# A change to a kernel

A Trainium2 kernel in Tile for eight cores. Each change is traced through the code before it is run; then its result is given, and at the end why.

## The inputs

From the reference program:

~~~python
kernel_name = 'mk_prb_d1_jaxref_r8_5c60a5'
~~~

The reference program's inputs, by name, type and shape, before any split over the cores:

~~~text
L0_attn_x: bfloat16 [16, 256, 128]
L0_attn_Wq: bfloat16 [128, 128]
L0_attn_bq: bfloat16 [128]
L0_attn_Wk: bfloat16 [128, 128]
L0_attn_bk: bfloat16 [128]
L0_attn_Wv: bfloat16 [128, 128]
L0_attn_bv: bfloat16 [128]
L0_attn_Wo: bfloat16 [128, 128]
L0_attn_bo: bfloat16 [128]
L0_attn_R: bfloat16 [8, 8]
L0_ffn_router_w: bfloat16 [8, 128]
L0_ffn_w1: bfloat16 [8, 512, 128]
L0_ffn_b1: bfloat16 [8, 512]
L0_ffn_w2: bfloat16 [8, 128, 512]
L0_ffn_b2: bfloat16 [8, 128]
~~~

## The kernel

This version passes the check below.

~~~python
import math
import concourse.bass as bass
from concourse import mybir
BF = mybir.dt.bfloat16
F32 = mybir.dt.float32
AF = mybir.ActivationFunctionType
ALU = mybir.AluOpType
AX = mybir.AxisListType
E, NT, C = 8, 4, 128
def input_shard_spec():
    return {"L0_attn_x": (("core_a", "core_b", "hbm"), None, None)}
def kernel(tc, ins, outs):
    nc = tc.nc
    x = ins["L0_attn_x"]
    Wq, Wk, Wv, Wo = (ins["L0_attn_W" + s] for s in "qkvo")
    bq, bk, bv, bo = (ins["L0_attn_b" + s] for s in "qkvo")
    R = ins["L0_attn_R"]
    rw = ins["L0_ffn_router_w"]
    w1, b1, w2, b2 = (ins["L0_ffn_" + s] for s in ("w1", "b1", "w2", "b2"))
    out = outs[0]
    with tc.sbuf_pool(name="const", bufs=1) as cp, tc.sbuf_pool(name="work", bufs=1) as wp, \
            tc.sbuf_pool(name="hp", bufs=8) as hp, \
            tc.psum_pool(name="tp", bufs=2) as tpp, tc.psum_pool(name="mm", bufs=4) as mmp, \
            tc.psum_pool(name="yp", bufs=2) as yp:
        x_sb = cp.tile([128, NT, C], BF, name="x_sb")
        nc.sync.dma_start(out=x_sb[:].rearrange("p (b j) c -> p b j c", b=2), in_=x[:, :, :].rearrange("b (p j) c -> p b j c", j=2))
        rw_sb = cp.tile([E, C], BF, name="rw_sb")
        nc.sync.dma_start(out=rw_sb[:], in_=rw[:, :])
        wn = {}
        for nm, w in (("q", Wq), ("k", Wk), ("v", Wv), ("o", Wo)):
            wn[nm] = cp.tile([128, 128], BF, name="wn" + nm)
            nc.scalar.dma_start(out=wn[nm][:], in_=w[:, :])
        w1n = cp.tile([128, E, 4, C], BF, name="w1n")
        w2n = cp.tile([128, E, 512], BF, name="w2n")
        for i in range(0, E, 2):
            nc.sync.dma_start(out=w1n[:, i:i + 2, :, :], in_=w1[i:i + 2, :, :].rearrange("e (p j) c -> p e j c", j=4))
            nc.sync.dma_start(out=w2n[:, i:i + 2, :], in_=w2[i:i + 2, :, :].rearrange("e c f -> c e f"))
        Rrep = cp.tile([128, 8], BF, name="Rrep")
        for h in range(16):
            nc.gpsimd.dma_start(out=Rrep[h * 8:(h + 1) * 8, :], in_=R[:, :]) if h == 0 else None
        bqk = cp.tile([128, 2], BF, name="bqk")
        nc.gpsimd.dma_start(out=bqk[:, 0:1], in_=bq[:].rearrange("(p o) -> p o", o=1))
        nc.gpsimd.dma_start(out=bqk[:, 1:2], in_=bk[:].rearrange("(p o) -> p o", o=1))
        bvo = cp.tile([1, 2, C], BF, name="bvo")
        nc.gpsimd.dma_start(out=bvo[:, 0, :], in_=bv[:].rearrange("(o c) -> o c", o=1))
        nc.gpsimd.dma_start(out=bvo[:, 1, :], in_=bo[:].rearrange("(o c) -> o c", o=1))
        b1b = cp.tile([128, E, 4], BF, name="b1b")
        nc.gpsimd.dma_start(out=b1b[:], in_=b1[:, :].rearrange("e (p j) -> p e j", j=4))
        b2_sb = cp.tile([E, C], BF, name="b2_sb")
        nc.gpsimd.dma_start(out=b2_sb[:], in_=b2[:, :])
        ones = cp.tile([128, 128], BF, name="ones")
        nc.vector.memset(ones[:], 1.0)
        eps = cp.tile([128, 1], F32, name="eps")
        nc.vector.memset(eps[:], 1e-5)
        eps8 = cp.tile([128, 1], F32, name="eps8")
        nc.vector.memset(eps8[:], 1e-8)
        ident = cp.tile([128, 128], BF, name="ident")
        nc.gpsimd.affine_select(out=ident[:], in_=ones[:], compare_op=ALU.is_equal, fill=0.0, base=0, pattern=[[-1, 128]], channel_multiplier=1)
        bd = cp.tile([128, 16, 8], BF, name="bd")
        nc.gpsimd.affine_select(out=bd[:], in_=ones[:].rearrange("p (h m) -> p h m", m=8), compare_op=ALU.is_ge, fill=0.0, base=0, pattern=[[-8, 16], [0, 8]], channel_multiplier=1)
        nc.gpsimd.affine_select(out=bd[:], in_=bd[:], compare_op=ALU.is_ge, fill=0.0, base=7, pattern=[[8, 16], [0, 8]], channel_multiplier=-1)
        bdf = bd[:].rearrange("p h m -> p (h m)")
        bdneg = cp.tile([128, 128], BF, name="bdneg")
        nc.vector.tensor_scalar(bdneg[:], bdf, -0.5, None, ALU.mult)
        iota8 = cp.tile([128, NT, E], F32, name="iota8")
        nc.gpsimd.iota(iota8[:], pattern=[[0, NT], [1, E]], base=0, channel_multiplier=0, allow_small_or_imprecise_dtypes=True)
        sel8 = cp.tile([8, 16, 8], BF, name="sel8")
        nc.vector.tensor_copy(sel8[:], ident[0:8, 0:8].rearrange("p (o m) -> p o m", o=1).broadcast_to([8, 16, 8]))
        rr_ps = mmp.tile([128, 512], F32, name="rr_ps", tag="mm")
        nc.tensor.matmul(rr_ps[:, 0:8], lhsT=sel8[:].rearrange("p h m -> p (h m)"), rhs=Rrep[0:8, :], start=True, stop=True)
        rr = cp.tile([128, 8], BF, name="rr")
        nc.vector.tensor_copy(rr[:], rr_ps[:, 0:8])
        bdr = cp.tile([128, 16, 8], BF, name="bdr")
        nc.vector.tensor_mul(bdr[:], bd[:], rr[:].rearrange("p (o m) -> p o m", o=1).broadcast_to([128, 16, 8]))
        bdrf = bdr[:].rearrange("p h m -> p (h m)")
        b1f = cp.tile([128, E, 4], F32, name="b1f")
        nc.gpsimd.tensor_copy(b1f[:], b1b[:])
        bqkf = cp.tile([128, 2], F32, name="bqkf")
        nc.gpsimd.tensor_copy(bqkf[:], bqk[:])
        st = wp.tile([128, NT, 6], F32, name="st")
        mv = wp.tile([128, NT, 2], F32, name="mv")
        for t in range(NT):
            nc.vector.bn_stats(st[:, t, :], x_sb[:, t, :])
            nc.vector.bn_aggr(mv[:, t, :], st[:, t, :])
        rstd = wp.tile([128, NT, 1], F32, name="rstd")
        sd = wp.tile([128, NT, 1], F32, name="sd")
        nc.scalar.activation(sd[:], mv[:, :, 1:2], AF.Sqrt, bias=eps[:])
        nc.vector.reciprocal(rstd[:], sd[:])
        xn = wp.tile([128, NT, C], BF, name="xn")
        for t in range(NT):
            nc.vector.tensor_scalar(xn[:, t, :], x_sb[:, t, :], mv[:, t, 0:1], rstd[:, t, :], ALU.subtract, ALU.mult)
        def transposes(srcs, dst, eng):
            n = len(srcs)
            ps = tpp.tile([128, 1024], BF, name="tps", tag="tp")
            for i, s in enumerate(srcs):
                nc.tensor.transpose(ps[:, i * 128:(i + 1) * 128], s, ident[:])
            (nc.vector.tensor_copy if eng == "v" else nc.scalar.copy)(dst, ps[:, 0:n * 128])
        xT = wp.tile([128, 512], BF, name="xT")
        xnT = wp.tile([128, 512], BF, name="xnT")
        wT = cp.tile([128, 4, 128], BF, name="wT")
        transposes([x_sb[:, t, :] for t in range(NT)], xT[:], "s")
        transposes([wn[k][:] for k in "qkvo"], wT[:].rearrange("p a b -> p (a b)"), "s")
        transposes([xn[:, t, :] for t in range(NT)], xnT[:], "v")
        rwT = cp.tile([128, 8], BF, name="rwT")
        rps = tpp.tile([128, 1024], BF, name="rps", tag="tp")
        nc.tensor.transpose(rps[:, 0:8], rw_sb[:], ident[0:8, 0:8])
        nc.vector.tensor_copy(rwT[:], rps[:, 0:8])
        lg = mmp.tile([128, 512], F32, name="lg", tag="mm")
        for t in range(NT):
            nc.tensor.matmul(lg[:, t * 8:t * 8 + 8], lhsT=xT[:, t * 128:(t + 1) * 128], rhs=rwT[:], start=True, stop=True)
        nc.tensor.matmul(lg[:, 32:40], lhsT=ones[:], rhs=rwT[:], start=True, stop=True)
        sS = wp.tile([128, E], F32, name="sS")
        nc.vector.tensor_copy(sS[:], lg[:, 32:40])
        lo = wp.tile([128, NT, E], F32, name="lo")
        nc.vector.tensor_tensor(lo[:], sS[:].rearrange("p (o e) -> p o e", o=1).broadcast_to([128, NT, E]), mv[:, :, 0:1].broadcast_to([128, NT, E]), ALU.mult)
        nc.vector.tensor_tensor(lo[:], lg[:, 0:32].rearrange("p (t e) -> p t e", e=E), lo[:], ALU.subtract)
        nc.vector.tensor_tensor(lo[:], lo[:], rstd[:].broadcast_to([128, NT, E]), ALU.mult)
        top = wp.tile([128, NT, 8], F32, name="top")
        tix = wp.tile([128, NT, 8], mybir.dt.uint32, name="tix")
        for t in range(NT):
            nc.vector.max(top[:, t, :], lo[:, t, :])
            nc.vector.max_index(tix[:, t, :], top[:, t, :], lo[:, t, :])
        tif = wp.tile([128, NT, 2], F32, name="tif")
        nc.vector.tensor_copy(tif[:], tix[:, :, 0:2])
        pe_ = wp.tile([128, NT, E], F32, name="pe_")
        nc.vector.tensor_tensor(pe_[:], lo[:], top[:, :, 0:1].broadcast_to([128, NT, E]), ALU.subtract)
        nc.scalar.activation(pe_[:], pe_[:], AF.Exp)
        ssum = wp.tile([128, NT], F32, name="ssum")
        nc.vector.reduce_sum(ssum[:], pe_[:], AX.X)
        msk = wp.tile([128, NT, E], F32, name="msk")
        msk2 = wp.tile([128, NT, E], F32, name="msk2")
        nc.vector.tensor_tensor(msk[:], iota8[:], tif[:, :, 0:1].broadcast_to([128, NT, E]), ALU.is_equal)
        nc.vector.tensor_tensor(msk2[:], iota8[:], tif[:, :, 1:2].broadcast_to([128, NT, E]), ALU.is_equal)
        nc.vector.tensor_tensor(msk[:], msk[:], msk2[:], ALU.add)
        nc.vector.tensor_tensor(pe_[:], pe_[:], msk[:], ALU.mult)
        den = wp.tile([128, NT, 1], F32, name="den")
        nc.vector.reduce_sum(den[:].rearrange("p t o -> p (t o)"), pe_[:], AX.X)
        nc.vector.scalar_tensor_tensor(den[:].rearrange("p t o -> p (t o)"), ssum[:], 1e-9, den[:].rearrange("p t o -> p (t o)"), ALU.mult, ALU.add)
        nc.vector.reciprocal(den[:], den[:])
        gate = wp.tile([128, NT, E], F32, name="gate")
        nc.vector.tensor_tensor(gate[:], pe_[:], den[:].broadcast_to([128, NT, E]), ALU.mult)
        gateb = wp.tile([128, NT, E], BF, name="gateb")
        nc.vector.tensor_copy(gateb[:], gate[:])
        gps = tpp.tile([128, 1024], BF, name="gps", tag="tp")
        for t in range(NT):
            nc.tensor.transpose(gps[0:8, t * 128:(t + 1) * 128], gateb[:, t, :], ident[:])
        gT = wp.tile([E, 512], BF, name="gT")
        nc.vector.tensor_copy(gT[:], gps[0:8, 0:512])
        isq = 1.0 / math.sqrt(8.0)
        qk = {}
        for i, nm in enumerate("qk"):
            ps = mmp.tile([128, 512], F32, name="ps" + nm, tag="mm")
            nc.tensor.matmul(ps[:], lhsT=wT[:, i, :], rhs=xnT[:], start=True, stop=True)
            t1 = wp.tile([128, 512], BF, name="t1" + nm)
            nc.vector.tensor_scalar(t1[:], ps[:], bqkf[:, i:i + 1], isq, ALU.add, ALU.mult)
            t2 = wp.tile([128, 512], BF, name="t2" + nm)
            nc.vector.tensor_mul(t2[:], t1[:], t1[:])
            qk[nm] = (t1, t2)
        aq = mmp.tile([128, 512], F32, name="aq", tag="mm")
        nc.tensor.matmul(aq[:], lhsT=bdrf, rhs=qk["q"][0][:], start=True, stop=False)
        nc.tensor.matmul(aq[:], lhsT=bdneg[:], rhs=qk["q"][1][:], start=False, stop=True)
        qp = wp.tile([128, 512], BF, name="qp")
        nc.scalar.activation(qp[:], aq[:], AF.Exp)
        ak = mmp.tile([128, 512], F32, name="ak", tag="mm")
        for t in range(NT):
            sl = slice(t * 128, (t + 1) * 128)
            nc.tensor.matmul(ak[:, sl], lhsT=qk["k"][0][:, sl], rhs=bdrf, start=True, stop=False)
            nc.tensor.matmul(ak[:, sl], lhsT=qk["k"][1][:, sl], rhs=bdneg[:], start=False, stop=True)
        kp = wp.tile([128, 512], BF, name="kp")
        nc.scalar.activation(kp[:], ak[:], AF.Exp)
        vps = mmp.tile([128, 512], F32, name="vps", tag="mm")
        for t in range(NT):
            sl = slice(t * 128, (t + 1) * 128)
            nc.tensor.matmul(vps[:, sl], lhsT=ones[0:1, :], rhs=bvo[:, 0, :], start=True, stop=False)
            nc.tensor.matmul(vps[:, sl], lhsT=xnT[:, sl], rhs=wT[:, 2, :], start=False, stop=True)
        vv = wp.tile([128, 512], BF, name="vv")
        nc.scalar.copy(vv[:], vps[:])
        kvps = mmp.tile([128, 512], F32, name="kvps", tag="mm")
        for b in range(2):
            for j in range(2):
                sl = slice((b * 2 + j) * 128, (b * 2 + j + 1) * 128)
                nc.tensor.matmul(kvps[:, b * 128:(b + 1) * 128], lhsT=kp[:, sl], rhs=vv[:, sl], start=(j == 0), stop=(j == 1))
        kvb = wp.tile([128, 2, 128], BF, name="kvb")
        nc.vector.tensor_mul(kvb[:], kvps[:, 0:256].rearrange("p (b f) -> p b f", b=2), bdf.rearrange("p (o f) -> p o f", o=1).broadcast_to([128, 2, 128]))
        zps = mmp.tile([128, 512], F32, name="zps", tag="mm")
        nc.tensor.matmul(zps[:], lhsT=bdf, rhs=qp[:], start=True, stop=True)
        z = wp.tile([128, 512], F32, name="z")
        nc.scalar.activation(z[:], zps[:], AF.Identity, bias=eps8[:])
        ops = mmp.tile([128, 512], F32, name="ops", tag="mm")
        for b in range(2):
            nc.tensor.matmul(ops[:, b * 256:(b + 1) * 256], lhsT=kvb[:, b, :], rhs=qp[:, b * 256:(b + 1) * 256], start=True, stop=True)
        oT = wp.tile([128, 512], BF, name="oT")
        nc.vector.reciprocal(z[:], z[:])
        nc.vector.tensor_mul(oT[:], ops[:], z[:])
        base = mmp.tile([128, 512], F32, name="base", tag="mm")
        for t in range(NT):
            sl = slice(t * 128, (t + 1) * 128)
            nc.tensor.matmul(base[:, sl], lhsT=ident[:], rhs=x_sb[:, t, :], start=True, stop=False)
            nc.tensor.matmul(base[:, sl], lhsT=ones[0:1, :], rhs=bvo[:, 1, :], start=False, stop=False)
            nc.tensor.matmul(base[:, sl], lhsT=gT[:, sl], rhs=b2_sb[:], start=False, stop=False)
            nc.tensor.matmul(base[:, sl], lhsT=oT[:, sl], rhs=wT[:, 3, :], start=False, stop=True)
        acc = wp.tile([128, NT, C], F32, name="acc")
        nc.scalar.copy(acc[:].rearrange("p t c -> p (t c)"), base[:])
        mine = wp.tile([128, NT, C], BF, name="mine")
        for e in range(E):
            w1T = cp.tile([128, 4, 128], BF, name=f"w1T{e}")
            w2T = cp.tile([128, 4, 128], BF, name=f"w2T{e}")
            transposes([w1n[:, e, j, :] for j in range(4)], w1T[:].rearrange("p a b -> p (a b)"), "v")
            w2v = w2n[:, e, :].rearrange("c (p j) -> c j p", j=4)
            transposes([w2v[:, j, :] for j in range(4)], w2T[:].rearrange("p a b -> p (a b)"), "s")
            hs = []
            for j in range(4):
                ps = mmp.tile([128, 512], F32, name="hps", tag="mm")
                nc.tensor.matmul(ps[:], lhsT=w1T[:, j, :], rhs=xnT[:], start=True, stop=True)
                h = hp.tile([128, 512], BF, name="h", tag="h")
                if j != 3:
                    nc.scalar.activation(h[:], ps[:], AF.Relu, bias=b1f[:, e, j:j + 1])
                else:
                    nc.vector.tensor_scalar(h[:], ps[:], b1f[:, e, j:j + 1], 0.0, ALU.add, ALU.max)
                hs.append(h)
            y = yp.tile([128, 512], F32, name="y", tag="y")
            for t in range(NT):
                sl = slice(t * 128, (t + 1) * 128)
                for j in range(4):
                    nc.tensor.matmul(y[:, sl], lhsT=hs[j][:, sl], rhs=w2T[:, j, :], start=(j == 0), stop=(j == 3))
            for t in range(NT):
                dst = mine if e == E - 1 else acc
                nc.vector.scalar_tensor_tensor(dst[:, t, :], y[:, t * 128:(t + 1) * 128], gate[:, t, e:e + 1], acc[:, t, :], ALU.mult, ALU.add)
        every = wp.tile([128, 8, NT * C], BF, name="every")
        with tc.collective(replica_groups=[list(range(8))], shared_outs=[every[:]], sems=1) as cc:
            (recv,) = cc.sems
            inc = cc.remote_dma_broadcast_einops(every[:], mine[:].rearrange("p t c -> p (t c)"), remote_sem=recv, repeat="R p f -> S p R f")
            cc.wait_inc(recv, inc, acquire=[every[:]])
        nc.sync.dma_start(out=out[:, :, :].rearrange("(r b) (p j) c -> p (r b) (j c)", b=2, j=2), in_=every[:].rearrange("p r (b f) -> p (r b) f", b=2))
~~~

## The check

Each version is built for the chip and then run in the instruction-level simulator with its race detector on. The run must end, and the outputs must be finite and agree with the reference within bounds. A version can fail by a data race, a semaphore race, a deadlock, NaN or inf, wrong values, a read of memory that it has not written, or a refusal by the build. The simulator fills memory that was never written with NaN and refuses most reads of bytes that still belong to an earlier tile. Tile gives a tile its slot at its first write; tiles of one tag take their slots in the order in which the code first writes them, while other ready work may be reordered; a deadlock over slots is found when the kernel is built.

## Change 1, to the kernel above

~~~diff
--- before.py
+++ after.py
@@ -1,234 +1,313 @@
 import math
-import concourse.bass as bass
 from concourse import mybir
 BF = mybir.dt.bfloat16
 F32 = mybir.dt.float32
+U32 = mybir.dt.uint32
 AF = mybir.ActivationFunctionType
 ALU = mybir.AluOpType
 AX = mybir.AxisListType
+ET = mybir.EngineType
 E, NT, C = 8, 4, 128
+MESH = ("core_a", "core_b", "hbm")
+AG = "R p f -> S p R f"
 def input_shard_spec():
-    return {"L0_attn_x": (("core_a", "core_b", "hbm"), None, None)}
+    return {
+        "L0_attn_x": (MESH, None, None),
+        "L0_ffn_w1": (MESH, None, None),
+        "L0_ffn_b1": (MESH, None),
+        "L0_ffn_w2": (MESH, None, None),
+    }
 def kernel(tc, ins, outs):
     nc = tc.nc
+    with tc.sbuf_pool(name="const", bufs=1) as cp, tc.sbuf_pool(name="work", bufs=1) as wp, \
+            tc.sbuf_pool(name="hp", bufs=12) as hp, tc.sbuf_pool(name="tmpp", bufs=3) as tmpp, \
+            tc.psum_pool(name="at", bufs=2) as atp, tc.psum_pool(name="hq", bufs=4) as hqp, \
+            tc.psum_pool(name="yp", bufs=2) as yp:
+        with tc.manual_schedule(engines={ET.PE, ET.Activation, ET.DVE, ET.Pool, ET.SP}):
+            body(tc, nc, ins, outs, cp, wp, hp, tmpp, atp, hqp, yp)
+def body(tc, nc, ins, outs, cp, wp, hp, tmpp, atp, hqp, yp):
     x = ins["L0_attn_x"]
-    Wq, Wk, Wv, Wo = (ins["L0_attn_W" + s] for s in "qkvo")
+    W = [ins["L0_attn_W" + s] for s in "qkvo"]
     bq, bk, bv, bo = (ins["L0_attn_b" + s] for s in "qkvo")
     R = ins["L0_attn_R"]
     rw = ins["L0_ffn_router_w"]
     w1, b1, w2, b2 = (ins["L0_ffn_" + s] for s in ("w1", "b1", "w2", "b2"))
     out = outs[0]
-    with tc.sbuf_pool(name="const", bufs=1) as cp, tc.sbuf_pool(name="work", bufs=1) as wp, \
-            tc.sbuf_pool(name="hp", bufs=8) as hp, \
-            tc.psum_pool(name="tp", bufs=2) as tpp, tc.psum_pool(name="mm", bufs=4) as mmp, \
-            tc.psum_pool(name="yp", bufs=2) as yp:
-        x_sb = cp.tile([128, NT, C], BF, name="x_sb")
-        nc.sync.dma_start(out=x_sb[:].rearrange("p (b j) c -> p b j c", b=2), in_=x[:, :, :].rearrange("b (p j) c -> p b j c", j=2))
-        rw_sb = cp.tile([E, C], BF, name="rw_sb")
-        nc.sync.dma_start(out=rw_sb[:], in_=rw[:, :])
-        wn = {}
-        for nm, w in (("q", Wq), ("k", Wk), ("v", Wv), ("o", Wo)):
-            wn[nm] = cp.tile([128, 128], BF, name="wn" + nm)
-            nc.scalar.dma_start(out=wn[nm][:], in_=w[:, :])
-        w1n = cp.tile([128, E, 4, C], BF, name="w1n")
-        w2n = cp.tile([128, E, 512], BF, name="w2n")
-        for i in range(0, E, 2):
-            nc.sync.dma_start(out=w1n[:, i:i + 2, :, :], in_=w1[i:i + 2, :, :].rearrange("e (p j) c -> p e j c", j=4))
-            nc.sync.dma_start(out=w2n[:, i:i + 2, :], in_=w2[i:i + 2, :, :].rearrange("e c f -> c e f"))
-        Rrep = cp.tile([128, 8], BF, name="Rrep")
-        for h in range(16):
-            nc.gpsimd.dma_start(out=Rrep[h * 8:(h + 1) * 8, :], in_=R[:, :]) if h == 0 else None
-        bqk = cp.tile([128, 2], BF, name="bqk")
-        nc.gpsimd.dma_start(out=bqk[:, 0:1], in_=bq[:].rearrange("(p o) -> p o", o=1))
-        nc.gpsimd.dma_start(out=bqk[:, 1:2], in_=bk[:].rearrange("(p o) -> p o", o=1))
-        bvo = cp.tile([1, 2, C], BF, name="bvo")
-        nc.gpsimd.dma_start(out=bvo[:, 0, :], in_=bv[:].rearrange("(o c) -> o c", o=1))
-        nc.gpsimd.dma_start(out=bvo[:, 1, :], in_=bo[:].rearrange("(o c) -> o c", o=1))
-        b1b = cp.tile([128, E, 4], BF, name="b1b")
-        nc.gpsimd.dma_start(out=b1b[:], in_=b1[:, :].rearrange("e (p j) -> p e j", j=4))
-        b2_sb = cp.tile([E, C], BF, name="b2_sb")
-        nc.gpsimd.dma_start(out=b2_sb[:], in_=b2[:, :])
-        ones = cp.tile([128, 128], BF, name="ones")
-        nc.vector.memset(ones[:], 1.0)
-        eps = cp.tile([128, 1], F32, name="eps")
-        nc.vector.memset(eps[:], 1e-5)
-        eps8 = cp.tile([128, 1], F32, name="eps8")
-        nc.vector.memset(eps8[:], 1e-8)
-        ident = cp.tile([128, 128], BF, name="ident")
-        nc.gpsimd.affine_select(out=ident[:], in_=ones[:], compare_op=ALU.is_equal, fill=0.0, base=0, pattern=[[-1, 128]], channel_multiplier=1)
-        bd = cp.tile([128, 16, 8], BF, name="bd")
-        nc.gpsimd.affine_select(out=bd[:], in_=ones[:].rearrange("p (h m) -> p h m", m=8), compare_op=ALU.is_ge, fill=0.0, base=0, pattern=[[-8, 16], [0, 8]], channel_multiplier=1)
-        nc.gpsimd.affine_select(out=bd[:], in_=bd[:], compare_op=ALU.is_ge, fill=0.0, base=7, pattern=[[8, 16], [0, 8]], channel_multiplier=-1)
-        bdf = bd[:].rearrange("p h m -> p (h m)")
+    D = C - 1
+    x_sb = cp.tile([128, NT, C], BF, name="x_sb")
+    w1n = cp.tile([128, 4, C], BF, name="w1n")
+    w2n = cp.tile([128, 512], BF, name="w2n")
+    wn = cp.tile([128, 4, C], BF, name="wn")
+    b1n = cp.tile([128, 4], BF, name="b1n")
+    rw_sb = cp.tile([E, C], BF, name="rw_sb")
+    w1f = cp.tile([128, 4, C], BF, name="w1f")
+    wf = cp.tile([128, 3, C], BF, name="wf")
+    bG = cp.tile([128, C], BF, name="bG")
+    Rr = cp.tile([8, 8], BF, name="Rr")
+    nc.scalar.dma_start(out=w1n[:], in_=w1[0, :, :].rearrange("(p j) c -> p j c", j=4))
+    nc.sync.dma_start(out=x_sb[:].rearrange("p (b j) c -> p b j c", b=2), in_=x[:, :, :].rearrange("b (p j) c -> p b j c", j=2))
+    nc.scalar.dma_start(out=b1n[:], in_=b1[0, :].rearrange("(p j) -> p j", j=4))
+    nc.sync.dma_start(out=w2n[:], in_=w2[0, :, :])
+    nc.scalar.dma_start(out=wn[:, 0, :], in_=W[0][:, :])
+    nc.sync.dma_start(out=wn[:, 1, :], in_=W[1][:, :])
+    nc.sync.dma_start(out=wn[:, 2, :], in_=W[2][:, :])
+    nc.scalar.preload_act_table_set("natural_log_exp_and_others")
+    nc.sync.dma_start(out=rw_sb[:], in_=rw[:, :])
+    nc.sync.dma_start(out=Rr[:], in_=R[:, :])
+    nc.sync.dma_start(out=wn[:, 3, :], in_=W[3][:, :])
+    ones = cp.tile([128, 128], BF, name="ones")
+    nc.vector.memset(ones[:], 1.0)
+    ident = cp.tile([128, 128], BF, name="ident")
+    nc.gpsimd.affine_select(out=ident[:], in_=ones[:], compare_op=ALU.is_equal, fill=0.0, base=0, pattern=[[-1, 128]], channel_multiplier=1)
+    warm = cp.tile([128, 512], BF, name="warm")
+    nc.vector.memset(warm[:], 1.0)
+    eps = cp.tile([128, 1], F32, name="eps")
+    nc.vector.memset(eps[:], 1e-5)
+    eps8 = cp.tile([128, 1], F32, name="eps8")
+    nc.vector.memset(eps8[:], 1e-8)
+    xn = wp.tile([128, NT, C], BF, name="xn")
+    nc.vector.memset(xn[:, :, D:C], 1.0)
+    gateb = wp.tile([128, NT, C], BF, name="gateb")
+    nc.vector.memset(gateb[:], 0.0)
+    nc.vector.memset(gateb[:, :, 32:33], 1.0)
+    nc.vector.memset(bG[:], 0.0)
+    nc.sync.dma_start(out=bG[0:8, :], in_=b2[:, :])
+    nc.sync.dma_start(out=bG[32:33, :], in_=bo[:].rearrange("(o c) -> o c", o=1))
+    bd = cp.tile([128, 16, 8], BF, name="bd")
+    nc.gpsimd.affine_select(out=bd[:], in_=ones[:].rearrange("p (h m) -> p h m", m=8), compare_op=ALU.is_ge, fill=0.0, base=0, pattern=[[-8, 16], [0, 8]], channel_multiplier=1)
+    nc.gpsimd.affine_select(out=bd[:], in_=bd[:], compare_op=ALU.is_ge, fill=0.0, base=7, pattern=[[8, 16], [0, 8]], channel_multiplier=-1)
+    bdf = bd[:].rearrange("p h m -> p (h m)")
+    for k, bb in enumerate((bq, bk, bv)):
+        nc.gpsimd.dma_start(out=wf[:, k, D:C], in_=bb[:].rearrange("(p o) -> p o", o=1))
+    sel8 = cp.tile([8, 16, 8], BF, name="sel8")
+    nc.gpsimd.tensor_copy(sel8[:], ident[0:8, 0:8].rearrange("p (o m) -> p o m", o=1).broadcast_to([8, 16, 8]))
+    def warmup(n, cols=512):
+        ps = atp.tile([128, 512], F32, name="wps", tag="at")
+        for _ in range(n):
+            nc.tensor.matmul(ps[:, 0:cols], lhsT=ones[:], rhs=warm[:, 0:cols], start=True, stop=True)
+    warmup(5)
+    def tr(ps, srcs, at=0):
+        for i, s in enumerate(srcs):
+            nc.tensor.transpose(ps[:, at + i * 128:at + (i + 1) * 128], s, ident[:])
+    def tps(pool, tag):
+        return pool.tile([128, 1024], BF, name="tps", tag=tag)
+    w1o = wp.tile([128, 512], BF, name="w1o")
+    w2o = wp.tile([128, 512], BF, name="w2o")
+    w1a = wp.tile([128, E, 512], BF, name="w1a")
+    w2a = wp.tile([128, E, 512], BF, name="w2a")
+    every = [wp.tile([128, 8, 256], BF, name=f"every{b}") for b in range(2)]
+    ps1 = [tps(hqp, "h"), tps(hqp, "h")]
+    for k in range(2):
+        js = slice(2 * k, 2 * k + 2)
+        nc.vector.tensor_tensor(w1f[:, js, 0:D], w1n[:, js, 0:D], w1n[:, js, D:C].broadcast_to([128, 2, D]), ALU.subtract)
+        if k == 0:
+            nc.vector.tensor_copy(w1f[:, :, D:C], b1n[:].rearrange("p (j o) -> p j o", o=1))
+    for k in range(2):
+        tr(ps1[k], [w1f[:, 2 * k + j, :] for j in range(2)])
+    nc.scalar.copy(w1o[:, 0:256], ps1[0][:, 0:256])
+    st = wp.tile([128, NT, 6], F32, name="st")
+    mv = wp.tile([128, NT, 2], F32, name="mv")
+    lnv = wp.tile([128, NT, 1], F32, name="lnv")
+    rstd = wp.tile([128, NT, 1], F32, name="rstd")
+    for t in range(NT):
+        nc.vector.bn_stats(st[:, t, :], x_sb[:, t, :])
+    nc.vector.tensor_copy(w1o[:, 256:512], ps1[1][:, 0:256])
+    for t in range(NT):
+        nc.vector.bn_aggr(mv[:, t, :], st[:, t, :])
+    nc.scalar.activation(lnv[:], mv[:, :, 1:2], AF.Ln, bias=eps[:])
+    nc.scalar.activation(rstd[:], lnv[:], AF.Exp, scale=-0.5)
+    w2v = w2n[:].rearrange("c (p j) -> c j p", j=4)
+    ps2 = tps(hqp, "h")
+    tr(ps2, [w2v[:, j, :] for j in range(4)])
+    nc.vector.tensor_copy(w2o[:], ps2[:, 0:512])
+    xT = wp.tile([128, 512], BF, name="xT")
+    xnT = wp.tile([128, 512], BF, name="xnT")
+    ps3 = tps(hqp, "h")
+    tr(ps3, [x_sb[:, t, :] for t in range(NT)])
+    nc.scalar.copy(xT[:], ps3[:, 0:512])
+    with tc.collective(replica_groups=[list(range(8))], shared_outs=[w1a[:], w2a[:], every[0][:], every[1][:]], sems=4) as cc:
+        for k, (dst, src) in enumerate(((w1a, w1o), (w2a, w2o))):
+            inc = cc.remote_dma_broadcast_einops(dst[:], src[:], remote_sem=cc.sems[k], repeat=AG)
+            cc.wait_inc(cc.sems[k], inc, acquire=[dst[:]])
+        for t in range(NT):
+            nc.vector.tensor_scalar(xn[:, t, 0:D], x_sb[:, t, 0:D], mv[:, t, 0:1], rstd[:, t, :], ALU.subtract, ALU.mult)
+        nc.vector.tensor_tensor(wf[:, :, 0:D], wn[:, 0:3, 0:D], wn[:, 0:3, D:C].broadcast_to([128, 3, D]), ALU.subtract)
+        ps4 = tps(atp, "at")
+        tr(ps4, [xn[:, t, :] for t in range(NT)])
+        nc.vector.tensor_copy(xnT[:], ps4[:, 0:512])
+        wT = cp.tile([128, 520], BF, name="wT")
+        ps5 = tps(atp, "at")
+        nc.tensor.transpose(ps5[:, 512:520], rw_sb[:], ident[0:8, 0:8])
+        tr(ps5, [wn[:, 3, :]], 384)
+        tr(ps5, [wf[:, 1, :], wf[:, 0, :], wf[:, 2, :]])
+        nc.scalar.copy(wT[:], ps5[:, 0:520])
+        wkT, wqT, wvT, woT, rwT = (wT[:, a:b] for a, b in ((0, 128), (128, 256), (256, 384), (384, 512), (512, 520)))
         bdneg = cp.tile([128, 128], BF, name="bdneg")
-        nc.vector.tensor_scalar(bdneg[:], bdf, -0.5, None, ALU.mult)
-        iota8 = cp.tile([128, NT, E], F32, name="iota8")
-        nc.gpsimd.iota(iota8[:], pattern=[[0, NT], [1, E]], base=0, channel_multiplier=0, allow_small_or_imprecise_dtypes=True)
-        sel8 = cp.tile([8, 16, 8], BF, name="sel8")
-        nc.vector.tensor_copy(sel8[:], ident[0:8, 0:8].rearrange("p (o m) -> p o m", o=1).broadcast_to([8, 16, 8]))
-        rr_ps = mmp.tile([128, 512], F32, name="rr_ps", tag="mm")
-        nc.tensor.matmul(rr_ps[:, 0:8], lhsT=sel8[:].rearrange("p h m -> p (h m)"), rhs=Rrep[0:8, :], start=True, stop=True)
+        nc.gpsimd.tensor_scalar(bdneg[:], bdf, -0.5, None, ALU.mult)
+        rr_ps = hqp.tile([128, 512], F32, name="rr_ps", tag="h")
+        nc.tensor.matmul(rr_ps[:, 0:8], lhsT=sel8[:].rearrange("p h m -> p (h m)"), rhs=Rr[:], start=True, stop=True)
         rr = cp.tile([128, 8], BF, name="rr")
         nc.vector.tensor_copy(rr[:], rr_ps[:, 0:8])
         bdr = cp.tile([128, 16, 8], BF, name="bdr")
-        nc.vector.tensor_mul(bdr[:], bd[:], rr[:].rearrange("p (o m) -> p o m", o=1).broadcast_to([128, 16, 8]))
+        nc.gpsimd.tensor_mul(bdr[:], bd[:], rr[:].rearrange("p (o m) -> p o m", o=1).broadcast_to([128, 16, 8]))
         bdrf = bdr[:].rearrange("p h m -> p (h m)")
-        b1f = cp.tile([128, E, 4], F32, name="b1f")
-        nc.gpsimd.tensor_copy(b1f[:], b1b[:])
-        bqkf = cp.tile([128, 2], F32, name="bqkf")
-        nc.gpsimd.tensor_copy(bqkf[:], bqk[:])
-        st = wp.tile([128, NT, 6], F32, name="st")
-        mv = wp.tile([128, NT, 2], F32, name="mv")
-        for t in range(NT):
-            nc.vector.bn_stats(st[:, t, :], x_sb[:, t, :])
-            nc.vector.bn_aggr(mv[:, t, :], st[:, t, :])
-        rstd = wp.tile([128, NT, 1], F32, name="rstd")
-        sd = wp.tile([128, NT, 1], F32, name="sd")
-        nc.scalar.activation(sd[:], mv[:, :, 1:2], AF.Sqrt, bias=eps[:])
-        nc.vector.reciprocal(rstd[:], sd[:])
-        xn = wp.tile([128, NT, C], BF, name="xn")
-        for t in range(NT):
-            nc.vector.tensor_scalar(xn[:, t, :], x_sb[:, t, :], mv[:, t, 0:1], rstd[:, t, :], ALU.subtract, ALU.mult)
-        def transposes(srcs, dst, eng):
-            n = len(srcs)
-            ps = tpp.tile([128, 1024], BF, name="tps", tag="tp")
-            for i, s in enumerate(srcs):
-                nc.tensor.transpose(ps[:, i * 128:(i + 1) * 128], s, ident[:])
-            (nc.vector.tensor_copy if eng == "v" else nc.scalar.copy)(dst, ps[:, 0:n * 128])
-        xT = wp.tile([128, 512], BF, name="xT")
-        xnT = wp.tile([128, 512], BF, name="xnT")
-        wT = cp.tile([128, 4, 128], BF, name="wT")
-        transposes([x_sb[:, t, :] for t in range(NT)], xT[:], "s")
-        transposes([wn[k][:] for k in "qkvo"], wT[:].rearrange("p a b -> p (a b)"), "s")
-        transposes([xn[:, t, :] for t in range(NT)], xnT[:], "v")
-        rwT = cp.tile([128, 8], BF, name="rwT")
-        rps = tpp.tile([128, 1024], BF, name="rps", tag="tp")
-        nc.tensor.transpose(rps[:, 0:8], rw_sb[:], ident[0:8, 0:8])
-        nc.vector.tensor_copy(rwT[:], rps[:, 0:8])
-        lg = mmp.tile([128, 512], F32, name="lg", tag="mm")
-        for t in range(NT):
-            nc.tensor.matmul(lg[:, t * 8:t * 8 + 8], lhsT=xT[:, t * 128:(t + 1) * 128], rhs=rwT[:], start=True, stop=True)
-        nc.tensor.matmul(lg[:, 32:40], lhsT=ones[:], rhs=rwT[:], start=True, stop=True)
-        sS = wp.tile([128, E], F32, name="sS")
-        nc.vector.tensor_copy(sS[:], lg[:, 32:40])
-        lo = wp.tile([128, NT, E], F32, name="lo")
-        nc.vector.tensor_tensor(lo[:], sS[:].rearrange("p (o e) -> p o e", o=1).broadcast_to([128, NT, E]), mv[:, :, 0:1].broadcast_to([128, NT, E]), ALU.mult)
-        nc.vector.tensor_tensor(lo[:], lg[:, 0:32].rearrange("p (t e) -> p t e", e=E), lo[:], ALU.subtract)
-        nc.vector.tensor_tensor(lo[:], lo[:], rstd[:].broadcast_to([128, NT, E]), ALU.mult)
-        top = wp.tile([128, NT, 8], F32, name="top")
-        tix = wp.tile([128, NT, 8], mybir.dt.uint32, name="tix")
-        for t in range(NT):
-            nc.vector.max(top[:, t, :], lo[:, t, :])
-            nc.vector.max_index(tix[:, t, :], top[:, t, :], lo[:, t, :])
-        tif = wp.tile([128, NT, 2], F32, name="tif")
-        nc.vector.tensor_copy(tif[:], tix[:, :, 0:2])
-        pe_ = wp.tile([128, NT, E], F32, name="pe_")
-        nc.vector.tensor_tensor(pe_[:], lo[:], top[:, :, 0:1].broadcast_to([128, NT, E]), ALU.subtract)
-        nc.scalar.activation(pe_[:], pe_[:], AF.Exp)
-        ssum = wp.tile([128, NT], F32, name="ssum")
-        nc.vector.reduce_sum(ssum[:], pe_[:], AX.X)
-        msk = wp.tile([128, NT, E], F32, name="msk")
-        msk2 = wp.tile([128, NT, E], F32, name="msk2")
-        nc.vector.tensor_tensor(msk[:], iota8[:], tif[:, :, 0:1].broadcast_to([128, NT, E]), ALU.is_equal)
-        nc.vector.tensor_tensor(msk2[:], iota8[:], tif[:, :, 1:2].broadcast_to([128, NT, E]), ALU.is_equal)
-        nc.vector.tensor_tensor(msk[:], msk[:], msk2[:], ALU.add)
-        nc.vector.tensor_tensor(pe_[:], pe_[:], msk[:], ALU.mult)
-        den = wp.tile([128, NT, 1], F32, name="den")
-        nc.vector.reduce_sum(den[:].rearrange("p t o -> p (t o)"), pe_[:], AX.X)
-        nc.vector.scalar_tensor_tensor(den[:].rearrange("p t o -> p (t o)"), ssum[:], 1e-9, den[:].rearrange("p t o -> p (t o)"), ALU.mult, ALU.add)
-        nc.vector.reciprocal(den[:], den[:])
-        gate = wp.tile([128, NT, E], F32, name="gate")
-        nc.vector.tensor_tensor(gate[:], pe_[:], den[:].broadcast_to([128, NT, E]), ALU.mult)
-        gateb = wp.tile([128, NT, E], BF, name="gateb")
-        nc.vector.tensor_copy(gateb[:], gate[:])
-        gps = tpp.tile([128, 1024], BF, name="gps", tag="tp")
-        for t in range(NT):
-            nc.tensor.transpose(gps[0:8, t * 128:(t + 1) * 128], gateb[:, t, :], ident[:])
-        gT = wp.tile([E, 512], BF, name="gT")
-        nc.vector.tensor_copy(gT[:], gps[0:8, 0:512])
+        iota8 = cp.tile([128, NT, E], F32, name="iota8")
+        nc.gpsimd.iota(iota8[:], pattern=[[0, NT], [1, E]], base=0, channel_multiplier=0, allow_small_or_imprecise_dtypes=True)
         isq = 1.0 / math.sqrt(8.0)
         qk = {}
-        for i, nm in enumerate("qk"):
-            ps = mmp.tile([128, 512], F32, name="ps" + nm, tag="mm")
-            nc.tensor.matmul(ps[:], lhsT=wT[:, i, :], rhs=xnT[:], start=True, stop=True)
+        def proj(nm, wt):
+            ps = atp.tile([128, 512], F32, name="ps" + nm, tag="at")
+            nc.tensor.matmul(ps[:], lhsT=wt, rhs=xnT[:], start=True, stop=True)
             t1 = wp.tile([128, 512], BF, name="t1" + nm)
-            nc.vector.tensor_scalar(t1[:], ps[:], bqkf[:, i:i + 1], isq, ALU.add, ALU.mult)
             t2 = wp.tile([128, 512], BF, name="t2" + nm)
-            nc.vector.tensor_mul(t2[:], t1[:], t1[:])
+            nc.vector.tensor_scalar(t1[:], ps[:], isq, None, ALU.mult)
+            nc.scalar.activation(t2[:], ps[:], AF.Square, scale=isq)
             qk[nm] = (t1, t2)
-        aq = mmp.tile([128, 512], F32, name="aq", tag="mm")
-        nc.tensor.matmul(aq[:], lhsT=bdrf, rhs=qk["q"][0][:], start=True, stop=False)
-        nc.tensor.matmul(aq[:], lhsT=bdneg[:], rhs=qk["q"][1][:], start=False, stop=True)
-        qp = wp.tile([128, 512], BF, name="qp")
-        nc.scalar.activation(qp[:], aq[:], AF.Exp)
-        ak = mmp.tile([128, 512], F32, name="ak", tag="mm")
+        proj("k", wkT)
+        proj("q", wqT)
+        vv = wp.tile([128, NT, C], BF, name="vv")
+        lo = wp.tile([128, NT, E], F32, name="lo")
+        lgs = wp.tile([128, NT + 1, E], F32, name="lgs")
+        lg = hqp.tile([128, 512], F32, name="lg", tag="h")
+        for t in range(NT):
+            nc.tensor.matmul(lg[:, t * 8:t * 8 + 8], lhsT=xT[:, t * 128:(t + 1) * 128], rhs=rwT, start=True, stop=True)
+        nc.tensor.matmul(lg[:, 32:40], lhsT=ones[:], rhs=rwT, start=True, stop=True)
+        nc.vector.tensor_copy(lgs[:].rearrange("p t e -> p (t e)"), lg[:, 0:40])
+        vps = hqp.tile([128, 512], F32, name="vps", tag="h")
+        for t in range(NT):
+            sl = slice(t * 128, (t + 1) * 128)
+            nc.tensor.matmul(vps[:, sl], lhsT=xnT[:, sl], rhs=wvT, start=True, stop=True)
+        nc.scalar.copy(vv[:].rearrange("p t c -> p (t c)"), vps[:])
+        bc = [128, NT, E]
+        nc.gpsimd.tensor_tensor(lo[:], lgs[:, NT:NT + 1, :].broadcast_to(bc), mv[:, :, 0:1].broadcast_to(bc), ALU.mult)
+        nc.gpsimd.tensor_tensor(lo[:], lgs[:, 0:NT, :], lo[:], ALU.subtract)
+        nc.gpsimd.tensor_tensor(lo[:], lo[:], rstd[:].broadcast_to(bc), ALU.mult)
+        ak = atp.tile([128, 512], F32, name="ak", tag="at")
         for t in range(NT):
             sl = slice(t * 128, (t + 1) * 128)
             nc.tensor.matmul(ak[:, sl], lhsT=qk["k"][0][:, sl], rhs=bdrf, start=True, stop=False)
             nc.tensor.matmul(ak[:, sl], lhsT=qk["k"][1][:, sl], rhs=bdneg[:], start=False, stop=True)
         kp = wp.tile([128, 512], BF, name="kp")
         nc.scalar.activation(kp[:], ak[:], AF.Exp)
-        vps = mmp.tile([128, 512], F32, name="vps", tag="mm")
-        for t in range(NT):
-            sl = slice(t * 128, (t + 1) * 128)
-            nc.tensor.matmul(vps[:, sl], lhsT=ones[0:1, :], rhs=bvo[:, 0, :], start=True, stop=False)
-            nc.tensor.matmul(vps[:, sl], lhsT=xnT[:, sl], rhs=wT[:, 2, :], start=False, stop=True)
-        vv = wp.tile([128, 512], BF, name="vv")
-        nc.scalar.copy(vv[:], vps[:])
-        kvps = mmp.tile([128, 512], F32, name="kvps", tag="mm")
+        aq = atp.tile([128, 512], F32, name="aq", tag="at")
+        nc.tensor.matmul(aq[:], lhsT=bdrf, rhs=qk["q"][0][:], start=True, stop=False)
+        nc.tensor.matmul(aq[:], lhsT=bdneg[:], rhs=qk["q"][1][:], start=False, stop=True)
+        qp = wp.tile([128, 512], BF, name="qp")
+        nc.scalar.activation(qp[:], aq[:], AF.Exp)
+        top = wp.tile([128, NT, 8], F32, name="top")
+        tix = wp.tile([128, NT, 8], U32, name="tix")
+        for t in range(NT):
+            nc.vector.max(top[:, t, :], lo[:, t, :])
+        for t in range(NT):
+            nc.vector.max_index(tix[:, t, :], top[:, t, :], lo[:, t, :])
+        pe_ = wp.tile([128, NT, E], F32, name="pe_")
+        nc.gpsimd.tensor_tensor(pe_[:], lo[:], top[:, :, 0:1].broadcast_to(bc), ALU.subtract)
+        tif = wp.tile([128, NT, 2], F32, name="tif")
+        nc.gpsimd.tensor_copy(tif[:], tix[:, :, 0:2])
+        msk = wp.tile([128, NT, E], F32, name="msk")
+        msk2 = wp.tile([128, NT, E], F32, name="msk2")
+        nc.gpsimd.tensor_tensor(msk[:], iota8[:], tif[:, :, 0:1].broadcast_to(bc), ALU.is_equal)
+        nc.gpsimd.tensor_tensor(msk2[:], iota8[:], tif[:, :, 1:2].broadcast_to(bc), ALU.is_equal)
+        nc.gpsimd.tensor_tensor(msk[:], msk[:], msk2[:], ALU.add)
+        hs, ys = {}, {}
+        gate = wp.tile([128, NT, E], F32, name="gate")
+        acc = wp.tile([128, NT, C], F32, name="acc")
+        mine = wp.tile([128, NT, C], BF, name="mine")
+        def hunit(e, t, eng):
+            ps = hqp.tile([128, 512], F32, name="hps", tag="h")
+            for j in range(4):
+                js = slice(j * 128, (j + 1) * 128)
+                nc.tensor.matmul(ps[:, js], lhsT=w1a[:, e, js], rhs=xnT[:, t * 128:(t + 1) * 128], start=True, stop=True)
+            h = hp.tile([128, 512], BF, name="h", tag="hs")
+            if eng == "s":
+                nc.scalar.activation(h[:], ps[:], AF.Relu)
+            else:
+                nc.vector.tensor_scalar(h[:], ps[:], 0.0, None, ALU.max)
+            hs[e, t] = h
+        def yunit(e, t, y, k):
+            h = hs[e, t]
+            for j in range(4):
+                js = slice(j * 128, (j + 1) * 128)
+                nc.tensor.matmul(y[:, k, :], lhsT=h[:, js], rhs=w2a[:, e, js], start=(j == 0), stop=(j == 3))
+        units = [(e, t) for b in range(2) for e in range(E) for t in (2 * b, 2 * b + 1)]
+        state = {"h": 0, "y": 0}
+        def h_next():
+            i = state["h"]
+            state["h"] += 1
+            e, t = units[i]
+            hunit(e, t, "v" if i % 8 in (2, 5, 7) else "s")
+        def y_next():
+            i = state["y"]
+            state["y"] += 1
+            e, t = units[i]
+            b = t // 2
+            g, k = divmod(i, 4)
+            if k == 0:
+                ys[g] = yp.tile([128, 4, C], F32, name="y", tag="y")
+            yunit(e, t, ys[g], k)
+            ts = slice(2 * b, 2 * b + 2)
+            if e >= E - 2:
+                dst = mine if e == E - 1 else acc
+                nc.vector.scalar_tensor_tensor(dst[:, t, :], ys[g][:, k, :], gate[:, t, e:e + 1], acc[:, t, :], ALU.mult, ALU.add)
+            elif k == 3:
+                tmp = tmpp.tile([128, 2, 2, C], BF, name="tmp", tag="tmp")
+                gb = gate[:, ts, e - 1:e + 1].rearrange("p t e -> p e t").rearrange("p e (t o) -> p e t o", o=1).broadcast_to([128, 2, 2, C])
+                nc.vector.tensor_tensor(tmp[:], ys[g][:].rearrange("p (e t) c -> p e t c", e=2), gb, ALU.mult)
+                for kk in range(2):
+                    nc.gpsimd.tensor_tensor(acc[:, ts, :], acc[:, ts, :], tmp[:, kk, :, :], ALU.add)
+            if i % 16 == 15:
+                inc = cc.remote_dma_broadcast_einops(every[b][:], mine[:, ts, :].rearrange("p t c -> p (t c)"), remote_sem=cc.sems[2 + b], repeat=AG)
+                cc.wait_inc(cc.sems[2 + b], inc, acquire=[every[b][:]])
+                nc.sync.dma_start(out=out[:, :, :].rearrange("(r b) (p j) c -> b p r (j c)", b=2, j=2)[b], in_=every[b][:])
+        for _ in range(2):
+            h_next()
+        kvps = atp.tile([128, 512], F32, name="kvps", tag="at")
         for b in range(2):
             for j in range(2):
-                sl = slice((b * 2 + j) * 128, (b * 2 + j + 1) * 128)
-                nc.tensor.matmul(kvps[:, b * 128:(b + 1) * 128], lhsT=kp[:, sl], rhs=vv[:, sl], start=(j == 0), stop=(j == 1))
+                t = b * 2 + j
+                nc.tensor.matmul(kvps[:, b * 128:(b + 1) * 128], lhsT=kp[:, t * 128:(t + 1) * 128], rhs=vv[:, t, :], start=(j == 0), stop=(j == 1))
         kvb = wp.tile([128, 2, 128], BF, name="kvb")
         nc.vector.tensor_mul(kvb[:], kvps[:, 0:256].rearrange("p (b f) -> p b f", b=2), bdf.rearrange("p (o f) -> p o f", o=1).broadcast_to([128, 2, 128]))
-        zps = mmp.tile([128, 512], F32, name="zps", tag="mm")
+        zps = atp.tile([128, 512], F32, name="zps", tag="at")
         nc.tensor.matmul(zps[:], lhsT=bdf, rhs=qp[:], start=True, stop=True)
         z = wp.tile([128, 512], F32, name="z")
-        nc.scalar.activation(z[:], zps[:], AF.Identity, bias=eps8[:])
-        ops = mmp.tile([128, 512], F32, name="ops", tag="mm")
+        nc.scalar.activation(pe_[:], pe_[:], AF.Exp)
+        nc.scalar.activation(z[:], zps[:], AF.Ln, bias=eps8[:])
+        nc.scalar.activation(z[:], z[:], AF.Exp, scale=-1.0)
+        ssum = wp.tile([128, NT], F32, name="ssum")
+        den = wp.tile([128, NT, 1], F32, name="den")
+        denf = den[:].rearrange("p t o -> p (t o)")
+        pm = wp.tile([128, NT, E], F32, name="pm")
+        nc.gpsimd.tensor_tensor(pm[:], pe_[:], msk[:], ALU.mult)
+        nc.vector.reduce_sum(ssum[:], pe_[:], AX.X)
+        h_next()
+        ops = atp.tile([128, 512], F32, name="ops", tag="at")
         for b in range(2):
             nc.tensor.matmul(ops[:, b * 256:(b + 1) * 256], lhsT=kvb[:, b, :], rhs=qp[:, b * 256:(b + 1) * 256], start=True, stop=True)
+        nc.vector.reduce_sum(denf, pm[:], AX.X)
+        nc.vector.scalar_tensor_tensor(denf, ssum[:], 1e-9, denf, ALU.mult, ALU.add)
+        nc.vector.reciprocal(den[:], den[:])
+        nc.gpsimd.tensor_tensor(gate[:], pm[:], den[:].broadcast_to(bc), ALU.mult)
+        nc.gpsimd.tensor_copy(gateb[:, :, 0:8], gate[:])
+        for _ in range(3):
+            h_next()
         oT = wp.tile([128, 512], BF, name="oT")
-        nc.vector.reciprocal(z[:], z[:])
         nc.vector.tensor_mul(oT[:], ops[:], z[:])
-        base = mmp.tile([128, 512], F32, name="base", tag="mm")
+        G = wp.tile([128, 512], BF, name="G")
+        ps6 = tps(atp, "at")
+        tr(ps6, [gateb[:, t, :] for t in range(NT)])
+        nc.vector.tensor_copy(G[:], ps6[:, 0:512])
+        for _ in range(2):
+            h_next()
+        base = atp.tile([128, 512], F32, name="base", tag="at")
         for t in range(NT):
             sl = slice(t * 128, (t + 1) * 128)
-            nc.tensor.matmul(base[:, sl], lhsT=ident[:], rhs=x_sb[:, t, :], start=True, stop=False)
-            nc.tensor.matmul(base[:, sl], lhsT=ones[0:1, :], rhs=bvo[:, 1, :], start=False, stop=False)
-            nc.tensor.matmul(base[:, sl], lhsT=gT[:, sl], rhs=b2_sb[:], start=False, stop=False)
-            nc.tensor.matmul(base[:, sl], lhsT=oT[:, sl], rhs=wT[:, 3, :], start=False, stop=True)
-        acc = wp.tile([128, NT, C], F32, name="acc")
-        nc.scalar.copy(acc[:].rearrange("p t c -> p (t c)"), base[:])
-        mine = wp.tile([128, NT, C], BF, name="mine")
-        for e in range(E):
-            w1T = cp.tile([128, 4, 128], BF, name=f"w1T{e}")
-            w2T = cp.tile([128, 4, 128], BF, name=f"w2T{e}")
-            transposes([w1n[:, e, j, :] for j in range(4)], w1T[:].rearrange("p a b -> p (a b)"), "v")
-            w2v = w2n[:, e, :].rearrange("c (p j) -> c j p", j=4)
-            transposes([w2v[:, j, :] for j in range(4)], w2T[:].rearrange("p a b -> p (a b)"), "s")
-            hs = []
-            for j in range(4):
-                ps = mmp.tile([128, 512], F32, name="hps", tag="mm")
-                nc.tensor.matmul(ps[:], lhsT=w1T[:, j, :], rhs=xnT[:], start=True, stop=True)
-                h = hp.tile([128, 512], BF, name="h", tag="h")
-                if j != 3:
-                    nc.scalar.activation(h[:], ps[:], AF.Relu, bias=b1f[:, e, j:j + 1])
-                else:
-                    nc.vector.tensor_scalar(h[:], ps[:], b1f[:, e, j:j + 1], 0.0, ALU.add, ALU.max)
-                hs.append(h)
-            y = yp.tile([128, 512], F32, name="y", tag="y")
-            for t in range(NT):
-                sl = slice(t * 128, (t + 1) * 128)
-                for j in range(4):
-                    nc.tensor.matmul(y[:, sl], lhsT=hs[j][:, sl], rhs=w2T[:, j, :], start=(j == 0), stop=(j == 3))
-            for t in range(NT):
-                dst = mine if e == E - 1 else acc
-                nc.vector.scalar_tensor_tensor(dst[:, t, :], y[:, t * 128:(t + 1) * 128], gate[:, t, e:e + 1], acc[:, t, :], ALU.mult, ALU.add)
-        every = wp.tile([128, 8, NT * C], BF, name="every")
-        with tc.collective(replica_groups=[list(range(8))], shared_outs=[every[:]], sems=1) as cc:
-            (recv,) = cc.sems
-            inc = cc.remote_dma_broadcast_einops(every[:], mine[:].rearrange("p t c -> p (t c)"), remote_sem=recv, repeat="R p f -> S p R f")
-            cc.wait_inc(recv, inc, acquire=[every[:]])
-        nc.sync.dma_start(out=out[:, :, :].rearrange("(r b) (p j) c -> p (r b) (j c)", b=2, j=2), in_=every[:].rearrange("p r (b f) -> p (r b) f", b=2))
+            nc.tensor.matmul(base[:, sl], lhsT=G[:, sl], rhs=bG[:], start=True, stop=False)
+            nc.tensor.matmul(base[:, sl], lhsT=oT[:, sl], rhs=woT, start=False, stop=True)
+        nc.vector.tensor_tensor(acc[:], base[:].rearrange("p (t c) -> p t c", t=NT), x_sb[:], ALU.add)
+        for i in range(32):
+            y_next()
+            lag = state["h"] - state["y"]
+            n = 2 if lag > 4 and i % 3 == 0 else 1
+            if state["h"] < 32 and lag <= 8:
+                h_next()
~~~

### Trace

1. The hunks in order.
- Shard spec: `w1`, `b1`, `w2` are now sharded over `MESH`, one expert per core.
- Pools: `atp` 2, `hqp` 4, `yp` 2 PSUM slots; `hp` 12, `tmpp` 3. The body runs under `tc.manual_schedule` for five engines.
- Loads: `w1n`, `w2n`, `b1n`, `wn`, `Rr`, `bG`, bias columns of `wf`; a table preload; `warmup(5)`.
- Biases fold into channel 127 (`D`) of `w1f`, `wf` and `xn`.
- Collective: four semaphores, `w1a`, `w2a`, `every[0..1]`.
- `rstd` and `z` through Ln and Exp; much router work moves to Pool.
- FFN: `hunit`/`yunit`, interleaved by `units`; `acc` is updated on Pool and DVE.
- Output: two broadcasts and two stores, one per `b`.

2. Does folding the bias keep the values? Normalised `xn` sums to zero over channels, so `xn_127 = -sum(xn_c)`, and W·xn equals the sum over c<127 of `(w_c - w_127) xn_c`. The lines form `w1n[:, js, 0:D]` minus `w1n[:, js, D:C]`, the same for `wn`, set `xn[:, :, D:C]` to 1.0, and put the bias in column D. After transposing, row 127 of the weight holds the bias against a row of ones. The cost is extra bf16 rounding of a difference, about the size of the rounding already present. `rw_sb` and `wn[:, 3]` stay unfolded; they multiply raw `xT` and `oT`. That matches.

3. Are all bytes of the folded tiles written? `w1f`: k=0 writes j 0..1 and column D of all four j; k=1 writes j 2..3. `wf`: columns 0..126 by DVE, column 127 by three Pool DMAs. `xn`: the memset plus four `tensor_scalar`. `wT` copies `ps5[:, 0:520]`: transposes fill 512:520, 384:512 and 0:384. The order k, q, v matches `wkT, wqT, wvT`. Closed.

4. `bG` and `gateb`. `bG` is zeroed, then rows 0..7 take `b2` and row 32 takes `bo`. `gateb` is zeroed, column 32 is 1, columns 0..7 take the gates. `ps6` transposes all 128 columns, so `G.T @ bG` gives gate·b2 + bo. `acc` then adds `x_sb` directly, replacing the identity matmul. Tile orders memset, DMA and Pool write by their overlap.

5. Expert layout. Core r loads `w1[0]` as f = 4p+j, and `w2v` uses the same split `c (p j)`. `w1o` is [c, (j p)] and `w2o` is [p, (j c)]. The broadcast `R p f -> S p R f` fills `w1a[:, R, :]`, with the same rank order as the passing output used for x. `hunit` contracts c and leaves h[p, token] at block j; `yunit` contracts p against `w2a[:, e, js]`. Right.

6. Loop by hand. `units` are (0,0),(0,1),(1,0),(1,1)... then t 2,3 from unit 16. Before the loop h=2+1+3+2=8. Trip 0: y=1, lag 7, h becomes 9. Trip 15: y=16, h=23, lag 7, h becomes 24. Trip 23: h=31, y=24, h becomes 32; then y finishes alone at 32. `n` is unused. At most 8 h tiles wait, against 12 slots, so the write of h(i+12) always follows `yunit(i)` in the code.

7. `y` groups: i=0..3 is group 0 with k = (e,t). At k=3, e=1: `gate[:, ts, 0:2]` rearranged to p e t agrees with `(e t)` of y. For e=6,7 the per-token path goes to `acc`, then `mine`. At i=15 all of `mine[:, 0:2]` is written; at i=31 `mine[:, 2:4]`. No expert is lost: 0..5 through `tmp`, 6 and 7 direct. Two adds per `tmp` on Pool update `acc` in order, and the DVE read for e=6 depends on them.

8. Could slots deadlock under fixed program order? A cycle needs a tile whose last use is coded at or after the first write of the tile that takes its slot. `atp`, 2 slots: wps, ps4, ps5, psk, psq, ak, aq, kvps, zps, ops, ps6, base. `ops` takes the slot of `kvps`, read earlier by `kvb`. `ps6` takes `zps`, read earlier by Ln. `base` takes `ops`, whose `oT` read precedes `ps6`. `hqp`, 4 slots: ps1 twice, ps2, ps3 are all copied before `rr_ps`; each later tile is read right after its matmuls. `yp`: group g+2 is first written after all reads of g. Every wait points backwards in the code, so no cycle exists.

9. PSUM. 2+4+2 slots of 2 KiB fill 8 banks exactly. `start=True` clears the bits of the whole bank, as the Trainium skill's PSUM page says. In `ak`, `base`, `kvps` and `y` each group ends before the next group in that bank starts, so no open sum loses its bits. For e=6,7 DVE reads `y[:, k]` before PE writes k+1 in that bank; Tile serialises same-bank pairs. `t1` and `t2` both read the projection from DVE and ACT; serialised likewise.

10. Operands. Pool touches `lgs`, `mv`, `lo`, `tix`, `msk`, `pm`, `den`, `tmp`, `acc`, `rr`, `bd`: all SBUF, which meets the rule that GpSimd cannot reach PSUM. `lg` is copied to `lgs` by DVE first. DVE ops take at most one PSUM tensor (`kvps`, `ops`, `base`, `ys`). SBUF pairs start at partition 0. Sums go to fp32 tiles.

11. Does Ln/Exp break anything? `exp(-0.5*ln(var+1e-5))` and `exp(-ln(z+1e-8))` have positive arguments, since a variance is not negative and `qp` is an exponential. Routing keeps its order, because `rstd` scales a whole token. Ln and Exp share the named set.

12. Collective. Each semaphore index 0..3 has one broadcast and one `wait_inc`, so no different increment meets a wait. Every core sends before it waits: w1 sent, w1 waited, then w2. A wait that blocks one engine in order cannot close a cycle, since `w1o` and `w2o` are produced by code before the collective. Matmuls on `w1a`/`w2a` and the stores of `every[b]` follow their `acquire`. Reading acquired buffers inside the block is new; how the builder treats it is not printed.

13. Output. `"(r b) (p j) c -> b p r (j c)"[b]` is [128, 8, 256], equal to `every[b]`; t = 2b+j agrees with the x load. The two stores are disjoint.

14. Weighing. Values, slots, banks and semaphores all close. The riskiest new access is the read of `w1a` by `hunit` inside the open collective, closed by `cc.wait_inc(cc.sems[k], inc, acquire=[dst[:]])`. The remaining doubt is builder behaviour around the manual schedule with waits, and added rounding from folding. The forecast is a pass.

Verdict before the run: it passes the check (chance of passing: 86 in 100).

### Result

The version was refused by the build.

~~~text
AssertionError: tensor_tensor on nc.gpsimd: is_equal with in0 dt.float32, in1 dt.float32 and out dt.float32 has no Pool-engine datapath: with a floating-point out the Pool engine runs only pow, or add, subtract and mult on floating-point inputs (neuron-cc: NCC_IBIR766 "the Pool engine only supports pow/add/subtract/mult for float TensorTensor", or NCC_IXCG966 / NCC_IXCG083 when in0 is a 32- or 64-bit integer); use nc.vector.tensor_tensor
~~~

## Trying a fix

The build refuses a `tensor_tensor` on `nc.gpsimd` with `is_equal`, in0, in1 and out all float32. With a floating-point output a Pool `tensor_tensor` runs only pow, or add, subtract and mult on floating-point inputs. The change moved the router masks to Pool: `msk` compares `iota8` with `tif[:, :, 0:1]` and `msk2` compares it with `tif[:, :, 1:2]`, all F32, so both lines have the fault. Step 10 of the trace checked Pool for PSUM operands, not for operations. A repair can supply an engine whose `tensor_tensor` can compare; the message names `nc.vector.tensor_tensor`, which the passing kernel used for the same operands. The other printed Pool `tensor_tensor` and `tensor_mul` calls are add, subtract or mult on floating-point inputs, so they stay.

~~~diff
--- before.py
+++ after.py
@@ -207,6 +207,6 @@
         msk = wp.tile([128, NT, E], F32, name="msk")
         msk2 = wp.tile([128, NT, E], F32, name="msk2")
-        nc.gpsimd.tensor_tensor(msk[:], iota8[:], tif[:, :, 0:1].broadcast_to(bc), ALU.is_equal)
-        nc.gpsimd.tensor_tensor(msk2[:], iota8[:], tif[:, :, 1:2].broadcast_to(bc), ALU.is_equal)
+        nc.vector.tensor_tensor(msk[:], iota8[:], tif[:, :, 0:1].broadcast_to(bc), ALU.is_equal)
+        nc.vector.tensor_tensor(msk2[:], iota8[:], tif[:, :, 1:2].broadcast_to(bc), ALU.is_equal)
         nc.gpsimd.tensor_tensor(msk[:], msk[:], msk2[:], ALU.add)
         hs, ys = {}, {}
~~~

Both comparisons now run on the engine that ran them in the passing kernel. The fixed order gains DVE waits on the Pool copy into `tif`, which itself needs only `max_index` results coded earlier on DVE, so no cycle forms. The Pool add into `msk` then waits for DVE. No tile or slot is added. The remaining risk is another refusal that this one hid, in the Pool casts, the manual schedule or the reads inside the collective. Chance of passing: 77 in 100.

The patched version passed the check.

The run confirms that with both compares on the Vector engine the version builds and passes, so the Pool casts and the reads inside the collective raised no second refusal. It was not run on a chip. The patch cures the fault for the check. It gives up one part of the change: the two mask compares leave Pool, while the `tif` copy and the mask add stay there. No other printed Pool call needs mending.

## Why change 1 failed

The rule that decides the case comes from the build's own message: a `tensor_tensor` operation is legal on Pool only if that engine has a datapath for it with the given dtypes, and a `tensor_tensor` compare with a floating-point output has none. Before the change, both compares were issued as `nc.vector.tensor_tensor`, and that choice of engine kept them legal.

On a chip. The build refuses this version, so no program exists and nothing reaches a chip.

The trace in hindsight. Step 10 went wrong. It listed `tix` and `msk` among the Pool operands and closed on memory alone: "all SBUF, which meets the rule that GpSimd cannot reach PSUM". It took a legal memory for a legal instruction and never set the ALU operation beside the dtypes. The diff itself raised the question: it removes `ALU.is_equal` on `nc.vector` and adds it on `nc.gpsimd`, so the engine was new for that operation.

Step 12 has a false reading too. `wait_inc` by default executes nothing and holds no engine, so the wait lines themselves block nothing; this core's later uses of the `acquire` buffers wait. No cycle forms because the sends of `w1o` and `w2o` are coded before any such use and depend on none.

Step 10's "Sums go to fp32 tiles" is not exact: for e=7 the last add writes `mine`, which is BF, as it did in the passing kernel. The refusal does not turn on it.

The slot count of step 6 holds, and the patched version leaves it as it was.

To carry over. When a change puts a `tensor_tensor` on Pool, check each call's ALU operation together with its input and output dtypes, not only whether its operands lie in SBUF: with a float output the message allows Pool only pow, or add, subtract and mult on floats.
